# A change to a kernel

A Trainium2 kernel in Tile for eight cores. Each change is traced through the code before it is run; then its result is given, and at the end why.

## The inputs

From the reference program:

~~~python
kernel_name = 'mk_adj_preln_d2_adj_r2_2d1a14'
~~~

The reference program's inputs, by name, type and shape, before any split over the cores:

~~~text
x: bfloat16 [2048, 512]
adj: bfloat16 [2048, 2048]
L0_gnn_W_seq: bfloat16 [512, 512]
L0_gnn_a1: bfloat16 [32]
L0_gnn_a2: bfloat16 [32]
L0_gnn_W_out: bfloat16 [512, 512]
L0_gnn_b_out: bfloat16 [512]
L1_gnn_W: bfloat16 [8, 512, 64]
L1_gnn_a1: bfloat16 [8, 64]
L1_gnn_a2: bfloat16 [8, 64]
L1_gnn_W1: bfloat16 [256, 512]
L1_gnn_b1: bfloat16 [256]
L1_gnn_W2: bfloat16 [128, 256]
L1_gnn_b2: bfloat16 [128]
L1_gnn_W3: bfloat16 [256, 128]
L1_gnn_b3: bfloat16 [256]
L1_gnn_W4: bfloat16 [512, 256]
L1_gnn_b4: bfloat16 [512]
~~~

## The kernel

This version passes the check below. Lines that stand in the diff are not repeated here, as marked.

~~~python
from contextlib import ExitStack
import concourse.bass as bass
from concourse import mybir
BF = mybir.dt.bfloat16
F16 = mybir.dt.float16
F32 = mybir.dt.float32
U32 = mybir.dt.uint32
AL = mybir.AluOpType
AF = mybir.ActivationFunctionType
AX = mybir.AxisListType
N = 2048
D = 512
NC = 8
CL = 50.0
ALPHA = 0.2
ET = 5
EC = ET * 128
ZC = 80
NS0, NS1 = 32, 8
C0, C1 = NS0 * 8, NS1 * 8
CC = C0 + C1
def input_shard_spec():
    return {}
def kernel(tc, ins, outs):
    nc = tc.nc
    out = outs[0]
    pid = nc.partition_id()
# ... lines 28 to 37 stand in the diff
            return ps.tile(shape, dt, tag="ps", name=name)
        xs = cp.tile([128, 2, D], BF, name="xs")
# ... lines 40 to 52 stand in the diff
                nc.sync.dma_start(ac1[:, :, s], ins[nm][:, :].flatten().rearrange("(k p) -> p k", p=128))
        w1l = cp.tile([128, 4, 8, 64], BF, name="w1l")
        for k in range(4):
            nc.sync.dma_start(w1l[:, k], ins["L1_gnn_W"][:, k * 128:(k + 1) * 128, :].rearrange("h p d -> p h d"))
        wout = cp.tile([128, 4, D], BF, name="wout")
        nc.sync.dma_start(wout[:], ins["L0_gnn_W_out"][:, :].rearrange("(k p) d -> p k d", p=128))
        W1n = cp.tile([128, 2, 512], BF, name="W1n")
        nc.sync.dma_start(W1n[:], ins["L1_gnn_W1"][:, :].rearrange("(t p) k -> p t k", p=128))
        W2n = cp.tile([128, 1, 256], BF, name="W2n")
        nc.sync.dma_start(W2n[:, 0], ins["L1_gnn_W2"][:, :])
        W3n = cp.tile([128, 2, 128], BF, name="W3n")
        nc.sync.dma_start(W3n[:], ins["L1_gnn_W3"][:, :].rearrange("(t p) k -> p t k", p=128))
        W4n = cp.tile([128, 4, 256], BF, name="W4n")
        nc.sync.dma_start(W4n[:], ins["L1_gnn_W4"][:, :].rearrange("(t p) k -> p t k", p=128))
        bor = cp.tile([1, 512], BF, name="bor")
        nc.sync.dma_start(bor[:], ins["L0_gnn_b_out"][:].unsqueeze(0))
        b4b = cp.tile([128, 512], BF, name="b4b")
        nc.sync.dma_start(b4b[:], ins["L1_gnn_b4"][:].partition_broadcast(128))
        bcb = cp.tile([128, 5], BF, name="bcb")
# ... lines 72 to 161 stand in the diff
                for s in range(2):
                    nc.tensor.matmul(psc[:], lhsT=hT[:, k, sl], rhs=wa[:, k, s], start=(k == 0 and s == 0), stop=(k == 3 and s == 1))
# ... lines 164 to 287 stand in the diff
            g1 = big([128, CC], "g1")
            nc.tensor.matmul(g1[:], lhsT=Rk, rhs=csnz[:], start=True, stop=True)
            g2 = big([128, CC], "g2")
            nc.tensor.matmul(g2[:], lhsT=Rk, rhs=cand[:], start=True, stop=False)
            nc.tensor.matmul(g2[:], lhsT=Rk, rhs=hc1[:], start=False, stop=False)
# ... lines 293 to 333 stand in the diff
            nB = H * (dh + 1) - 272
            rc = wk.tile([128, 16], F32, tag="rc", name="rc")
            nc.vector.tensor_scalar(rc[:, 0:H], num[1][:, nB - H:nB], 1e-30, None, AL.max)
            rd = wk.tile([128, 16], F32, tag="rd", name="rd")
            nc.vector.reciprocal(rd[:, 0:H], rc[:, 0:H])
# ... lines 339 to 360 stand in the diff
                pt = sml([128, nk, 128], "pt", BF)
                for k in range(nk):
# ... lines 363 to 380 stand in the diff
                nc.tensor.matmul(po[:], lhsT=hidT[:, k, t * 128:(t + 1) * 128], rhs=wout[:, k], start=False, stop=(k == 3))
            ng = wk.tile([128, D], F32, tag="ng", name="ng")
# ... lines 383 to 420 stand in the diff
        nc.vector.tensor_copy(pay2[:, 0], hs[:])
# ... lines 422 to 438 stand in the diff
        nc.vector.tensor_scalar(mhl[:, :, 0], msum[:], 1.0 / N, None, AL.mult)
        nc.vector.scalar_tensor_tensor(mhl[:, :, 1], msum[:], 1.0 / N, mhl[:, :, 0], AL.mult, AL.subtract)
        pmr = sml([2, D], "pmr")
        for k in range(4):
            nc.tensor.matmul(pmr[:], lhsT=mhl[:, k], rhs=w1f[:, k], start=(k == 0), stop=(k == 3))
# ... lines 444 to 462 stand in the diff
                py = sml([128, 256], "py")
                for k in range(nk):
                    nc.tensor.matmul(py[:], lhsT=wt[:, k, m * 128:(m + 1) * 128], rhs=src[:, k], start=(k == 0), stop=(k == nk - 1))
                if m == 0:
                    nc.scalar.activation(y[:, m], py[:], AF.Relu, bias=bcf[:, bo + m:bo + m + 1])
                else:
                    nc.vector.tensor_scalar(y[:, m], py[:], bcf[:, bo + m:bo + m + 1], 0.0, AL.add, AL.max)
            return y
        y1 = ffn(W1T, encT, 4, 2, 0, "y1")
        y2 = ffn(W2T, y1, 2, 1, 2, "y2")
# ... lines 473 to 484 stand in the diff
~~~

## The check

Each version is built for the chip and then run in the instruction-level simulator with its race detector on. The run must end, and the outputs must be finite and agree with the reference within bounds. A version can fail by a data race, a semaphore race, a deadlock, NaN or inf, wrong values, a read of memory that it has not written, or a refusal by the build. The simulator fills memory that was never written with NaN and refuses most reads of bytes that still belong to an earlier tile. Tile gives a tile its slot at its first write; tiles of one tag take their slots in the order in which the code first writes them, while other ready work may be reordered; a deadlock over slots is found when the kernel is built.

## Change 1, to the kernel above

~~~diff
--- before.py
+++ after.py
@@ -28,10 +28,12 @@
     with ExitStack() as st:
         cp = st.enter_context(tc.tile_pool(name="const", bufs=1))
         wk = st.enter_context(tc.tile_pool(name="work", bufs=2))
-        pp = st.enter_context(tc.tile_pool(name="ptile", bufs=4))
+        pp = st.enter_context(tc.tile_pool(name="ptile", bufs=3))
         dp = st.enter_context(tc.tile_pool(name="dram", bufs=1, space=bass.MemoryType.DRAM))
         ps = st.enter_context(tc.tile_pool(name="ps", bufs=2, space=bass.MemoryType.PSUM))
         pb = st.enter_context(tc.tile_pool(name="pb", bufs=6, space=bass.MemoryType.PSUM))
+        ET_ = mybir.EngineType
+        st.enter_context(tc.manual_schedule(engines={ET_.DVE, ET_.Activation, ET_.PE, ET_.Pool}))
         def big(shape, name, dt=F32):
             return pb.tile(shape, dt, tag="big", name=name)
         def sml(shape, name, dt=F32):
@@ -40,13 +42,15 @@
         xv = ins["x"][:, :].rearrange("(t p c) d -> c p t d", t=2, c=NC)[bass.ds(pid, 1)].squeeze(0)
         nc.sync.dma_start(xs[:], xv)
         wseq = cp.tile([128, 4, D], BF, name="wseq")
-        nc.scalar.dma_start(wseq[:], ins["L0_gnn_W_seq"][:, :].rearrange("(k p) d -> p k d", p=128))
+        nc.sync.dma_start(wseq[:], ins["L0_gnn_W_seq"][:, :].rearrange("(k p) d -> p k d", p=128))
         ac0 = cp.tile([128, 2], BF, name="ac0")
         for s, nm in enumerate(("L0_gnn_a1", "L0_gnn_a2")):
             for q in range(4):
-                nc.sync.dma_start(ac0[32 * q:32 * q + 32, s:s + 1], ins[nm][:].unsqueeze(1))
+                nc.scalar.dma_start(ac0[32 * q:32 * q + 32, s:s + 1], ins[nm][:].unsqueeze(1))
         anat = cp.tile([128, 2, N], BF, name="anat")
-        nc.sync.dma_start(anat[:], ins["adj"][:, :].rearrange("(t p c) j -> c p t j", t=2, c=NC)[bass.ds(pid, 1)].squeeze(0))
+        av = ins["adj"][:, :].rearrange("(t p c) j -> c p t j", t=2, c=NC)[bass.ds(pid, 1)].squeeze(0)
+        for t in range(2):
+            nc.sync.dma_start(anat[:, t], av[:, t])
         ac1 = cp.tile([128, 4, 2], BF, name="ac1")
         with nc.allow_non_contiguous_dma(reason="column layout"):
             for s, nm in enumerate(("L1_gnn_a1", "L1_gnn_a2")):
@@ -72,90 +76,51 @@
         with nc.allow_non_contiguous_dma(reason="column layout"):
             for nm, o, n in (("L1_gnn_b1", 0, 2), ("L1_gnn_b2", 2, 1), ("L1_gnn_b3", 3, 2)):
                 nc.sync.dma_start(bcb[:, o:o + n], ins[nm][:].rearrange("(k p) -> p k", p=128))
-        ident = cp.tile([128, 128], BF, name="ident")
-        nc.gpsimd.memset(ident[:], 0.0)
-        nc.gpsimd.affine_select(out=ident[:], in_=ident[:], compare_op=AL.not_equal, fill=1.0, base=0, pattern=[[-1, 128]], channel_multiplier=1)
-        ones = cp.tile([128, 256], BF, name="ones")
-        nc.vector.memset(ones[:], 1.0)
-        mhalf = cp.tile([128, 1], F32, name="mhalf")
-        nc.vector.memset(mhalf[:], -0.5)
-        dum = cp.tile([128, 512], BF, name="dum")
-        nc.vector.memset(dum[:], 0.0)
-        warm = cp.tile([1, 1], F32, name="warm")
-        nc.scalar.activation(warm[:], ones[0:1, 0:1], AF.Exp)
-        dps = sml([128, 512], "dps")
-        for _ in range(14):
-            nc.tensor.matmul(dps[:], lhsT=dum[:, 0:128], rhs=dum[:], start=True, stop=True)
+        def iota(dst, pattern, base=0, cm=0):
+            nc.gpsimd.iota(dst, pattern=pattern, base=base, channel_multiplier=cm, allow_small_or_imprecise_dtypes=True)
         def blkdiag(H, name):
             dh = D // H
-            m = wk.tile([128, 4, H], BF, tag="bm", name="bm")
+            m = wk.tile([128, 4, H], BF, tag="bm" + name, name=name, bufs=1)
             nc.gpsimd.memset(m[:], 1.0)
             nc.gpsimd.affine_select(out=m[:], in_=m[:], compare_op=AL.is_ge, fill=0.0, base=0, pattern=[[128, 4], [-dh, H]], channel_multiplier=1)
             nc.gpsimd.affine_select(out=m[:], in_=m[:], compare_op=AL.is_ge, fill=0.0, base=dh - 1, pattern=[[-128, 4], [dh, H]], channel_multiplier=-1)
             return m
-        m0 = blkdiag(16, "m0")
-        bl0 = cp.tile([128, 4, 2, 16], BF, name="bl0")
-        for s in range(2):
-            nc.gpsimd.tensor_tensor(bl0[:, :, s], m0[:], ac0[:, s:s + 1].unsqueeze(2).to_broadcast([128, 4, 16]), AL.mult)
-        keyrow0 = cp.tile([128, N], BF, name="keyrow0")
-        nc.gpsimd.iota(keyrow0[:].rearrange("p (k s) -> p k s", s=NS0), pattern=[[1, N // NS0], [0, NS0]], base=1, channel_multiplier=0, allow_small_or_imprecise_dtypes=True)
-        keyi1 = cp.tile([128, N // NS1], F32, name="keyi1")
-        nc.gpsimd.iota(keyi1[:], pattern=[[1, N // NS1]], base=1, channel_multiplier=0, allow_small_or_imprecise_dtypes=True)
-        keyrow1 = cp.tile([128, N], BF, name="keyrow1")
-        nc.gpsimd.tensor_scalar(keyrow1[:].rearrange("p (k s) -> p k s", s=NS1), keyi1[:].unsqueeze(2).to_broadcast([128, N // NS1, NS1]), 0.25, None, AL.mult)
-        tri = cp.tile([128, 128], F32, name="tri")
-        nc.gpsimd.memset(tri[:], 1.0)
-        nc.gpsimd.affine_select(out=tri[:], in_=tri[:], compare_op=AL.is_gt, fill=0.0, base=0, pattern=[[1, 128]], channel_multiplier=-1)
-        hc1 = cp.tile([128, CC], BF, name="hc1")
-        nc.gpsimd.iota(hc1[:, 0:C0].rearrange("p (a b k) -> p a b k", b=8, k=8), pattern=[[0, 4], [64, 8], [0, 8]], base=0, channel_multiplier=0, allow_small_or_imprecise_dtypes=True)
-        nc.gpsimd.iota(hc1[:, C0:CC].rearrange("p (b k) -> p b k", k=8), pattern=[[64, 8], [0, 8]], base=512, channel_multiplier=0, allow_small_or_imprecise_dtypes=True)
-        hi2 = cp.tile([128, CC], F32, name="hi2")
-        nc.gpsimd.iota(hi2[:, 0:C0].rearrange("p (a b) -> p a b", b=64), pattern=[[1, 4], [0, 64]], base=-4, channel_multiplier=0, allow_small_or_imprecise_dtypes=True)
-        nc.gpsimd.iota(hi2[:, C0:CC], pattern=[[0, C1]], base=-1, channel_multiplier=0, allow_small_or_imprecise_dtypes=True)
-        hc2 = cp.tile([128, CC], BF, name="hc2")
-        nc.gpsimd.tensor_scalar(hc2[:], hi2[:], 0.25, None, AL.mult)
-        iotaz = cp.tile([128, ZC], F32, name="iotaz")
-        nc.gpsimd.iota(iotaz[:], pattern=[[1, ZC]], base=0, channel_multiplier=0, allow_small_or_imprecise_dtypes=True)
-        iotae = cp.tile([128, EC], F16, name="iotae")
-        nc.gpsimd.iota(iotae[:], pattern=[[1, EC]], base=0, channel_multiplier=0, allow_small_or_imprecise_dtypes=True)
-        iotap1 = cp.tile([128, ET], F32, name="iotap1")
-        nc.gpsimd.iota(iotap1[:], pattern=[[0, ET]], base=1, channel_multiplier=1, allow_small_or_imprecise_dtypes=True)
-        tilo = cp.tile([128, ET], F32, name="tilo")
-        nc.gpsimd.iota(tilo[:], pattern=[[128, ET]], base=0, channel_multiplier=0, allow_small_or_imprecise_dtypes=True)
-        zer = cp.tile([128, CC], BF, name="zer")
-        nc.gpsimd.memset(zer[:], 0.0)
-        m1 = blkdiag(8, "m1")
-        bl1 = cp.tile([128, 4, 2, 8], BF, name="bl1")
-        for s in range(2):
-            nc.gpsimd.tensor_tensor(bl1[:, :, s], m1[:], ac1[:, :, s:s + 1].to_broadcast([128, 4, 8]), AL.mult)
-        def transpose_rows(src_t, dst, t):
-            pt = sml([128, 4, 128], "pt", BF)
+        def tr4(src, name="pt"):
+            pt = sml([128, 4, 128], name, BF)
             for k in range(4):
-                nc.tensor.transpose(pt[:, k], src_t[:, k * 128:(k + 1) * 128], ident[:])
-            nc.scalar.copy(dst[:, :, t * 128:(t + 1) * 128], pt[:])
-        def fold_a(W, bl, H, name):
+                nc.tensor.transpose(pt[:, k], src[:, k * 128:(k + 1) * 128], ident[:])
+            return pt
+        def copy(eng, dst, src):
+            if eng is nc.scalar:
+                eng.copy(dst, src)
+            else:
+                eng.tensor_copy(dst, src)
+        def fold_t(W, k, eng):
+            pt = tr4(W[:, k])
+            wt = wk.tile([128, 4, 128], BF, tag="wt", name="wt", bufs=4)
+            copy(eng, wt[:], pt[:])
+            return wt
+        def fold_m(pw, wt, bl, k):
+            for o in range(4):
+                nc.tensor.matmul(pw[:, k], lhsT=wt[:, o], rhs=bl[:, o].rearrange("p s h -> p (s h)"), start=(o == 0), stop=(o == 3))
+        def fold_out(pw, H, name):
             wa = cp.tile([128, 4, 2, 2 * H], BF, name=name)
-            pw = big([128, 4, 2 * H], "pw")
-            for k in range(4):
-                pt = sml([128, 4, 128], "pt", BF)
-                for o in range(4):
-                    nc.tensor.transpose(pt[:, o], W[:, k, o * 128:(o + 1) * 128], ident[:])
-                wt = wk.tile([128, 4, 128], BF, tag="wt", name="wt")
-                nc.scalar.copy(wt[:], pt[:])
-                for o in range(4):
-                    nc.tensor.matmul(pw[:, k], lhsT=wt[:, o], rhs=bl[:, o].rearrange("p s h -> p (s h)"), start=(o == 0), stop=(o == 3))
             nc.scalar.copy(wa[:, :, 0], pw[:])
             nc.vector.tensor_tensor(wa[:, :, 1], pw[:], wa[:, :, 0], AL.subtract)
             return wa
-        def rstd(var, t, name):
-            rs = wk.tile([128, 1], F32, tag="rs", name="rs", bufs=4)
+        def rstd(var, name):
+            rs = cp.tile([128, 1], F32, name=name)
             ve = wk.tile([128, 1], F32, tag="ve", name="ve")
             nc.gpsimd.tensor_scalar(ve[:], var, 1e-5, None, AL.add)
             nc.gpsimd.tensor_tensor(rs[:], ve[:], mhalf[:], AL.pow)
             return rs
-        def payload(pay, rr, hT, W, wa, rs, t, H):
-            dh = D // H
-            HW = H * (dh + 1)
+        def stats(src):
+            bst = wk.tile([128, 6], F32, tag="bst", name="bst")
+            nc.vector.bn_stats(bst[:], src)
+            mv = wk.tile([128, 2], F32, tag="bmv", name="bmv")
+            nc.vector.bn_aggr(mv[:], bst[:])
+            return mv
+        def proj(hT, W, wa, t, H):
             sl = slice(t * 128, (t + 1) * 128)
             psc = sml([128, 2 * H], "psc")
             for k in range(4):
@@ -164,124 +129,216 @@
             pv = big([128, D], "pv")
             for k in range(4):
                 nc.tensor.matmul(pv[:], lhsT=hT[:, k, sl], rhs=W[:, k], start=(k == 0), stop=(k == 3))
+            return psc, pv
+        def payload(pay, rr, pr, rs, t, H):
+            psc, pv = pr
+            dh = D // H
+            HW = H * (dh + 1)
             sc = wk.tile([128, 32], F32, tag="sc", name="sc")
             nc.vector.tensor_scalar(sc[:, 0:2 * H], psc[:], rs[:], None, AL.mult)
-            bcl = wk.tile([128, 16], F32, tag="bcl", name="bcl")
-            nc.vector.tensor_scalar(bcl[:, 0:H], sc[:, H:2 * H], CL, -CL, AL.min, AL.max)
-            vf = wk.tile([128, 16], F32, tag="vf", name="vf")
-            nc.scalar.activation(vf[:, 0:H], bcl[:, 0:H], AF.Exp, scale=ALPHA)
-            nc.scalar.activation(pay[:, HW - H:HW], bcl[:, 0:H], AF.Exp, scale=ALPHA)
-            nc.scalar.activation(pay[:, HW:HW + H], bcl[:, 0:H], AF.Exp, scale=1 - ALPHA)
-            nc.vector.tensor_copy(pay[:, HW + H:HW + 2 * H], sc[:, H:2 * H])
-            nc.vector.tensor_tensor(pay[:, HW + 2 * H:HW + 3 * H], sc[:, H:2 * H], pay[:, HW + H:HW + 2 * H], AL.subtract)
-            nc.vector.scalar_tensor_tensor(pay[:, 0:D].rearrange("p (d h) -> p h d", h=H), pv[:].rearrange("p (h d) -> p h d", h=H), rs[:], vf[:, 0:H].unsqueeze(2).to_broadcast([128, H, dh]), AL.mult, AL.mult)
-            ac = wk.tile([128, 16], F32, tag="ac", name="ac")
-            nc.vector.tensor_scalar(ac[:, 0:H], sc[:, 0:H], -CL, None, AL.max)
-            nc.scalar.activation(rr[:, t], ac[:, 0:H], AF.Exp, scale=-(1 - ALPHA))
+            cl = wk.tile([128, 32], F32, tag="cl", name="cl")
+            nc.vector.tensor_scalar(cl[:, 0:2 * H], sc[:, 0:2 * H], CL, -CL, AL.min, AL.max)
+            vf = pay[:, HW - H:HW]
+            nc.scalar.activation(vf, cl[:, H:2 * H], AF.Exp, scale=ALPHA)
+            nc.scalar.activation(pay[:, HW:HW + 2 * H].rearrange("p (h u) -> p h u", u=2), cl[:, H:2 * H].unsqueeze(2).to_broadcast([128, H, 2]), AF.Exp, scale=1 - ALPHA)
+            nc.scalar.activation(rr[:, t], cl[:, 0:H], AF.Exp, scale=-(1 - ALPHA))
+            o = HW + 2 * H
+            nc.gpsimd.tensor_copy(pay[:, o:o + H], sc[:, H:2 * H])
+            nc.gpsimd.tensor_tensor(pay[:, o + H:o + 2 * H], sc[:, H:2 * H], pay[:, o:o + H], AL.subtract)
+            nc.vector.scalar_tensor_tensor(pay[:, 0:D].rearrange("p (d h) -> p h d", h=H), pv[:].rearrange("p (h d) -> p h d", h=H), rs[:], vf.unsqueeze(2).to_broadcast([128, H, dh]), AL.mult, AL.mult)
         def bcast(dst, src):
             with tc.collective(replica_groups=[list(range(NC))], shared_outs=[dst], sems=1) as cc:
                 (recv,) = cc.sems
-                cc.remote_dma_broadcast_einops(dst, src, remote_sem=recv, repeat="R p f -> S p R f" if dst.shape[0] == 128 else "R p f -> S R p f")
+                cc.remote_dma_broadcast_einops(dst, src, remote_sem=recv, repeat="R p f -> S p R f" if False else "R p f -> S R p f" if dst.shape[0] == NC else "R p f -> S p R f")
                 cc.wait_inc(recv, 16, acquire=[dst])
-        PW0 = 33 * 16 + 48
-        PW1 = 65 * 8 + 24
+        PW0 = 33 * 16 + 64
+        PW1 = 65 * 8 + 32
+        ident = cp.tile([128, 128], BF, name="ident")
+        nc.gpsimd.memset(ident[:], 0.0)
+        nc.gpsimd.affine_select(out=ident[:], in_=ident[:], compare_op=AL.not_equal, fill=1.0, base=0, pattern=[[-1, 128]], channel_multiplier=1)
+        m0 = blkdiag(16, "m0")
+        m1 = blkdiag(8, "m1")
+        dum = cp.tile([128, 512], BF, name="dum")
+        nc.vector.memset(dum[:], 0.0)
+        ones = cp.tile([128, 256], BF, name="ones")
+        nc.vector.memset(ones[:], 1.0)
+        mhalf = cp.tile([128, 1], F32, name="mhalf")
+        nc.vector.memset(mhalf[:], -0.5)
+        warm = cp.tile([1, 1], F32, name="warm")
+        nc.scalar.activation(warm[:], ones[0:1, 0:1], AF.Exp)
+        dps = sml([128, 512], "dps")
+        for _ in range(8):
+            nc.tensor.matmul(dps[:], lhsT=dum[:, 0:128], rhs=dum[:], start=True, stop=True)
         hT0 = cp.tile([128, 4, 256], BF, name="hT0")
-        rs0 = []
-        for t in range(2):
-            bst = wk.tile([128, 6], F32, tag="bst", name="bst")
-            nc.vector.bn_stats(bst[:], xs[:, t])
-            mv = wk.tile([128, 2], F32, tag="bmv", name="bmv")
-            nc.vector.bn_aggr(mv[:], bst[:])
+        rs0, hr0 = [], []
+        for t in range(2):
+            mv = stats(xs[:, t])
             hr = wk.tile([128, D], BF, tag="hr", name="hr")
             nc.vector.tensor_scalar(hr[:], xs[:, t], mv[:, 0:1], 0.0, AL.subtract, AL.max)
-            rs0.append(rstd(mv[:, 1:2], t, "rs0"))
-            transpose_rows(hr, hT0, t)
-        wa0 = fold_a(wseq, bl0, 16, "wa0")
+            hr0.append(hr)
+            rs0.append(rstd(mv[:, 1:2], f"rs0{t}"))
+        bl0 = cp.tile([128, 4, 2, 16], BF, name="bl0")
+        for s in range(2):
+            nc.gpsimd.tensor_tensor(bl0[:, :, s], m0[:], ac0[:, s:s + 1].unsqueeze(2).to_broadcast([128, 4, 16]), AL.mult)
+        pth = tr4(hr0[0])
+        nc.scalar.copy(hT0[:, :, 0:128], pth[:])
+        wts = [fold_t(wseq, 0, nc.scalar), fold_t(wseq, 1, nc.vector)]
+        pth = tr4(hr0[1])
+        nc.scalar.copy(hT0[:, :, 128:256], pth[:])
+        wts.append(fold_t(wseq, 2, nc.vector))
+        wts.append(fold_t(wseq, 3, nc.scalar))
+        pw = big([128, 4, 32], "pw")
+        for k in range(4):
+            fold_m(pw, wts[k], bl0, k)
+        wa0 = fold_out(pw, 16, "wa0")
+        keyrow0 = cp.tile([128, N], BF, name="keyrow0")
+        iota(keyrow0[:].rearrange("p (k s) -> p k s", s=NS0), [[1, N // NS0], [0, NS0]], base=1)
         r0 = cp.tile([128, 2, 16], BF, name="r0")
         ev0 = []
         tab0 = dp.tile([N, PW0], BF, name="tab0")
+        prj = [proj(hT0, wseq, wa0, t, 16) for t in range(2)]
         for t in range(2):
             pay = cp.tile([128, PW0], BF, name=f"pay0{t}")
-            payload(pay, r0, hT0, wseq, wa0, rs0[t], t, 16)
+            payload(pay, r0, prj[t], rs0[t], t, 16)
             ev = cp.tile([128, NC, PW0], BF, name=f"ev0{t}")
             bcast(ev[:], pay[:])
-            nc.sync.dma_start(tab0[:].rearrange("(r t p) w -> t p r w", t=2, p=128)[t], ev[:])
             ev0.append(ev)
+        for t in range(2):
+            nc.sync.dma_start(tab0[:].rearrange("(r t p) w -> t p r w", t=2, p=128)[t], ev0[t][:])
+        keyrow1 = cp.tile([128, N], BF, name="keyrow1")
+        iota(keyrow1[:].rearrange("p (k s) -> p k s", s=NS1), [[1, N // NS1], [0, NS1]], base=1)
+        tri = cp.tile([128, 128], F32, name="tri")
+        nc.gpsimd.memset(tri[:], 1.0)
+        nc.gpsimd.affine_select(out=tri[:], in_=tri[:], compare_op=AL.is_gt, fill=0.0, base=0, pattern=[[1, 128]], channel_multiplier=-1)
+        iotam = cp.tile([128, 128], F32, name="iotam")
+        iota(iotam[:].rearrange("p (a b) -> p a b", a=2), [[0, 2], [1, 64]])
+        iotax = cp.tile([128, 128], F32, name="iotax")
+        iota(iotax[:].rearrange("p (a b) -> p a b", a=8), [[0, 8], [1, 16]], base=64)
+        m8 = cp.tile([128, 8], F32, name="m8")
+        nc.gpsimd.memset(m8[:], 1.0)
+        nc.gpsimd.affine_select(out=m8[:], in_=m8[:], compare_op=AL.is_ge, fill=0.0, base=0, pattern=[[-16, 8]], channel_multiplier=1)
+        nc.gpsimd.affine_select(out=m8[:], in_=m8[:], compare_op=AL.is_ge, fill=0.0, base=15, pattern=[[16, 8]], channel_multiplier=-1)
+        hc1 = cp.tile([128, CC], BF, name="hc1")
+        iota(hc1[:, 0:C0].rearrange("p (a b k) -> p a b k", b=8, k=8), [[0, 4], [64, 8], [0, 8]])
+        iota(hc1[:, C0:CC].rearrange("p (b k) -> p b k", k=8), [[64, 8], [0, 8]], base=512)
+        hc2 = cp.tile([128, CC], BF, name="hc2")
+        for a in range(4):
+            nc.gpsimd.memset(hc2[:, a * 64:(a + 1) * 64], 0.25 * a - 1.0)
+        nc.gpsimd.memset(hc2[:, C0:CC], -0.25)
+        iotae = cp.tile([128, EC], F16, name="iotae")
+        iota(iotae[:], [[1, EC]])
+        iotap1 = cp.tile([128, ET], F32, name="iotap1")
+        iota(iotap1[:], [[0, ET]], base=1, cm=1)
+        tilo = cp.tile([128, ET], F32, name="tilo")
+        iota(tilo[:], [[128, ET]])
+        zer = cp.tile([128, CC], BF, name="zer")
+        nc.gpsimd.memset(zer[:], 0.0)
         xm1 = cp.tile([128, 2, D], F32, name="xm1")
-        nc.gpsimd.tensor_scalar(xm1[:], xs[:], -1.0, None, AL.add)
+        for t in range(2):
+            nc.gpsimd.tensor_scalar(xm1[:, t], xs[:, t], -1.0, None, AL.add)
+        Obf = cp.tile([128, 33, 16], BF, name="Obf")
+        nc.gpsimd.memset(Obf[:], 0.0)
+        Obx = cp.tile([128, 33, 16], BF, name="Obx")
+        bcf = cp.tile([128, 5], F32, name="bcf")
+        nc.gpsimd.tensor_copy(bcf[:], bcb[:])
+        bl1 = cp.tile([128, 4, 2, 8], BF, name="bl1")
+        for s in range(2):
+            nc.gpsimd.tensor_tensor(bl1[:, :, s], m1[:], ac1[:, :, s:s + 1].to_broadcast([128, 4, 8]), AL.mult)
         deg = cp.tile([128, 2], F32, name="deg")
         for t in range(2):
             dj = wk.tile([128, N], BF, tag="dj", name="dj", bufs=1)
             nc.scalar.activation(dj[:], anat[:, t], AF.Copy, accum_out=deg[:, t:t + 1])
+        cand = cp.tile([128, CC], BF, name="cand")
+        key0 = cp.tile([128, N], BF, name="key0")
+        nc.vector.tensor_tensor(key0[:], anat[:, 0], keyrow0[:], AL.mult)
+        for s in range(NS0):
+            nc.vector.max(cand[:, s * 8:(s + 1) * 8], key0[:].rearrange("p (k s) -> p s k", s=NS0)[:, s])
         z = cp.tile([128, 2], F32, name="z")
         nc.vector.tensor_scalar(z[:], deg[:], 0.0, None, AL.is_equal)
         zn = cp.tile([128, 1], F32, name="zn")
         nc.vector.tensor_tensor(zn[:], z[:, 0:1], z[:, 1:2], AL.add)
         pzo = sml([128, 1], "pzo")
         nc.tensor.matmul(pzo[:], lhsT=tri[:], rhs=zn[:], start=True, stop=True)
+        key1 = cp.tile([128, N], BF, name="key1")
+        nc.vector.tensor_tensor(key1[:], anat[:, 1], keyrow1[:], AL.mult)
         zoff = cp.tile([128, 2], F32, name="zoff")
         nc.vector.tensor_copy(zoff[:, 0:1], pzo[:])
         nc.vector.tensor_tensor(zoff[:, 1:2], pzo[:], z[:, 0:1], AL.add)
-        Z = cp.tile([128, 2, ZC], BF, name="Z")
-        for t in range(2):
-            nc.vector.tensor_scalar(Z[:, t], iotaz[:], zoff[:, t:t + 1], z[:, t:t + 1], AL.is_equal, AL.mult)
-        ZT = cp.tile([ZC, 2, 128], BF, name="ZT")
-        pz = sml([ZC, 2, 128], "pz", BF)
-        for t in range(2):
-            nc.tensor.transpose(pz[:, t], Z[:, t], ident[:])
-        nc.scalar.copy(ZT[:], pz[:])
-        zd = cp.tile([128, 2, 2], BF, name="zd")
-        nc.vector.tensor_copy(zd[:], z[:].unsqueeze(2).to_broadcast([128, 2, 2]))
-        zT2 = cp.tile([2, 2, 128], BF, name="zT2")
-        pz2 = sml([2, 2, 128], "pz2", BF)
-        for t in range(2):
-            nc.tensor.transpose(pz2[:, t], zd[:, t], ident[:])
-        nc.scalar.copy(zT2[:], pz2[:])
-        rzb = cp.tile([128, ZC, 16], BF, name="rzb")
+        Zm = cp.tile([128, 2, 128], BF, name="Zm")
+        Zx = cp.tile([128, 2, 128], BF, name="Zx")
+        for t in range(2):
+            nc.vector.tensor_scalar(Zm[:, t], iotam[:], zoff[:, t:t + 1], z[:, t:t + 1], AL.is_equal, AL.mult)
+            nc.vector.tensor_scalar(Zx[:, t], iotax[:], zoff[:, t:t + 1], z[:, t:t + 1], AL.is_equal, AL.mult)
+        rzb = cp.tile([128, 16, ZC], BF, name="rzb")
         for g in range(3):
             n = 6 if g < 2 else 4
             pr = sml([128, 6, ZC], "pr")
             for u in range(n):
                 h = g * 6 + u
                 for t in range(2):
-                    nc.tensor.matmul(pr[:, u], lhsT=r0[:, t, h:h + 1].to_broadcast([128, 128]), rhs=Z[:, t], start=(t == 0), stop=(t == 1))
-            nc.scalar.copy(rzb[:].rearrange("p z h -> p h z")[:, g * 6:g * 6 + n], pr[:, 0:n])
-        cand = cp.tile([128, CC], BF, name="cand")
-        key0 = cp.tile([128, N], BF, name="key0")
-        nc.vector.tensor_tensor(key0[:], anat[:, 0], keyrow0[:], AL.mult)
-        key1 = cp.tile([128, N], BF, name="key1")
-        nc.gpsimd.tensor_tensor(key1[:], anat[:, 1], keyrow1[:], AL.mult)
-        for s in range(NS0):
-            nc.vector.max(cand[:, s * 8:(s + 1) * 8], key0[:].rearrange("p (k s) -> p s k", s=NS0)[:, s])
+                    lh = r0[:, t, h:h + 1].to_broadcast([128, 128])
+                    nc.tensor.matmul(pr[:, u, 0:64], lhsT=lh, rhs=Zm[:, t, 0:64], start=(t == 0), stop=(t == 1))
+                for t in range(2):
+                    lh = r0[:, t, h:h + 1].to_broadcast([128, 128])
+                    nc.tensor.matmul(pr[:, u, 64:80], lhsT=lh, rhs=Zx[:, t, 0:16], start=(t == 0), stop=(t == 1))
+            nc.scalar.copy(rzb[:, g * 6:g * 6 + n], pr[:, 0:n])
+        ZT = cp.tile([128, 2, 2, 128], BF, name="ZT")
+        pz = sml([128, 4, 128], "pz", BF)
+        for t in range(2):
+            nc.tensor.transpose(pz[:, t], Zm[:, t], ident[:])
+            nc.tensor.transpose(pz[:, 2 + t], Zx[:, t], ident[:])
+        nc.scalar.copy(ZT[:].rearrange("p a t c -> p (a t) c"), pz[:])
+        zd = cp.tile([128, 2, 2], BF, name="zd")
+        nc.vector.tensor_copy(zd[:], z[:].unsqueeze(2).to_broadcast([128, 2, 2]))
+        zT2 = cp.tile([2, 2, 128], BF, name="zT2")
+        pz2 = sml([2, 2, 128], "pz2", BF)
+        for t in range(2):
+            nc.tensor.transpose(pz2[:, t], zd[:, t], ident[:])
+        nc.scalar.copy(zT2[:], pz2[:])
         for s in range(NS1):
             nc.vector.max(cand[:, C0 + s * 8:C0 + (s + 1) * 8], key1[:].rearrange("p (k s) -> p s k", s=NS1)[:, s])
+        Om = [big([128, 4, 66], "O") for _ in range(2)]
+        Ox = [big([128, 8, 33], "O") for _ in range(2)]
+        def chunk(jc):
+            t, c = jc // 8, jc % 8
+            ev = ev0[t]
+            P = pp.tile([128, 16, ZC], BF, tag="P", name="P")
+            nc.vector.tensor_tensor(P[:].rearrange("p h (y u) -> p h y u", u=2), rzb[:].rearrange("p h (y u) -> p h y u", u=2), ev[:, c, 528:560].rearrange("p (h u) -> p h u", u=2).unsqueeze(2).to_broadcast([128, 16, ZC // 2, 2]), AL.max)
+            vv = ev[:, c, 0:528].rearrange("p (d h) -> p h d", h=16)
+            for b in range(8):
+                nc.tensor.matmul(Om[b // 4][:, b % 4], lhsT=P[:, 2 * b:2 * b + 2, 0:64], rhs=vv[:, 2 * b:2 * b + 2], start=(jc == 0 and b % 4 == 0), stop=(jc == 15), skip_group_check=True)
+            for b in range(2):
+                nc.tensor.matmul(Ox[b][:], lhsT=P[:, 8 * b:8 * b + 8, 64:80], rhs=vv[:, 8 * b:8 * b + 8], start=(jc == 0), stop=(jc == 15))
+        nc.vector.tensor_scalar(cand[:, C0:CC], cand[:, C0:CC], 0.25, None, AL.mult)
         nz = cp.tile([128, CC], BF, name="nz")
         nc.vector.tensor_scalar(nz[:], cand[:], 0.0, None, AL.is_gt)
         cs = cp.tile([128, CC], BF, name="cs")
         nc.vector.tensor_tensor_scan(cs[:], nz[:], zer[:], 0.0, AL.add, AL.add)
-        csnz = cp.tile([128, CC], BF, name="csnz")
-        nc.vector.tensor_tensor(csnz[:], cs[:], nz[:], AL.mult)
         cnt = cp.tile([128, 1], F32, name="cnt")
         nc.vector.tensor_copy(cnt[:], cs[:, CC - 1:CC])
         poff = sml([128, 1], "poff")
         nc.tensor.matmul(poff[:], lhsT=tri[:], rhs=cnt[:], start=True, stop=True)
+        csnz = cp.tile([128, CC], BF, name="csnz")
+        nc.vector.tensor_tensor(csnz[:], cs[:], nz[:], AL.mult)
+        chunk(0)
         off = cp.tile([128, 2], F32, name="off")
         nc.vector.tensor_copy(off[:, 0:1], poff[:])
         nc.vector.tensor_tensor(off[:, 1:2], poff[:], cnt[:], AL.add)
-        ra = wk.tile([128, EC], BF, tag="ra", name="ra")
+        ra = wk.tile([128, EC], BF, tag="ra", name="ra", bufs=1)
         nc.vector.tensor_scalar(ra[:], iotae[:], off[:, 0:1], None, AL.is_ge)
+        offc = cp.tile([128, ET], BF, name="offc")
+        nc.vector.tensor_scalar(offc[:], tilo[:], -1.0, off[:, 0:1], AL.mult, AL.add)
         RE = cp.tile([128, EC], BF, name="RE")
         nc.vector.scalar_tensor_tensor(RE[:], iotae[:], off[:, 1:2], ra[:], AL.is_lt, AL.mult)
-        offc = cp.tile([128, ET], BF, name="offc")
-        nc.vector.tensor_scalar(offc[:], tilo[:], -1.0, off[:, 0:1], AL.mult, AL.add)
         ids = cp.tile([128, ET], F32, name="ids")
         S = cp.tile([128, ET, 2, 128], BF, name="S")
         te = cp.tile([128, 2, ET], F32, name="te")
         idx = cp.tile([128, ET], U32, name="idx")
+        rank = cp.tile([128, ET], F32, name="rank")
         prk = sml([128, ET], "prk")
         for k in range(ET):
             nc.tensor.matmul(prk[:, k:k + 1], lhsT=RE[:, k * 128:(k + 1) * 128], rhs=offc[:, k:k + 1], start=True, stop=True)
-        rank = cp.tile([128, ET], F32, name="rank")
+        chunk(1)
         nc.vector.tensor_tensor(rank[:], iotap1[:], prk[:], AL.subtract)
         for k in range(ET):
             Rk = RE[:, k * 128:(k + 1) * 128]
@@ -293,41 +350,43 @@
             nc.tensor.matmul(g2[:], lhsT=Rk, rhs=hc2[:], start=False, stop=True)
             g2s = wk.tile([128, CC], F32, tag="g2s", name="g2s")
             nc.scalar.copy(g2s[:], g2[:])
-            junk = wk.tile([128, CC], F32, tag="junk", name="junk")
+            chunk(2 + k)
+            junk = wk.tile([128, CC], F32, tag="junk", name="junk", bufs=1)
             nc.vector.scalar_tensor_tensor(junk[:], g1[:], rank[:, k:k + 1], g2s[:], AL.is_equal, AL.mult, accum_out=ids[:, k:k + 1])
         nc.vector.tensor_scalar(te[:, 1], ids[:], 512.0, None, AL.is_ge)
-        nc.vector.tensor_scalar(te[:, 0], te[:, 1], -1.0, 1.0, AL.mult, AL.add)
         idf = cp.tile([128, ET], F32, name="idf")
         nc.vector.scalar_tensor_tensor(idf[:], te[:, 1], -512.0, ids[:], AL.mult, AL.add)
         nc.vector.tensor_scalar(idx[:], idf[:], 4.0, None, AL.mult)
-        for k in range(ET):
-            pt = sml([128, 128], "pt2", BF)
-            nc.tensor.transpose(pt[:], RE[:, k * 128:(k + 1) * 128], ident[:])
-            for t in range(2):
-                nc.scalar.mul(S[:, k, t], pt[:], te[:, t, k:k + 1])
+        nc.vector.tensor_scalar(te[:, 0], te[:, 1], -1.0, 1.0, AL.mult, AL.add)
         def edge_r(rr, H, name):
             pr = sml([128, ET, 2 * H], "pre")
             for k in range(ET):
                 nc.tensor.matmul(pr[:, k], lhsT=RE[:, k * 128:(k + 1) * 128], rhs=rr[:].rearrange("p t h -> p (t h)"), start=True, stop=True)
-            re2 = wk.tile([128, 2, ET, 16], F32, tag="re2", name="re2")
+            re2 = wk.tile([128, 2, ET, 16], F32, tag="re2", name="re2", bufs=1)
             for t in range(2):
                 nc.vector.tensor_tensor(re2[:, t, :, 0:H], pr[:, :, t * H:(t + 1) * H], te[:, t].unsqueeze(2).to_broadcast([128, ET, H]), AL.mult)
             re = cp.tile([128, ET, H], BF, name=name)
             nc.vector.tensor_tensor(re[:], re2[:, 0, :, 0:H], re2[:, 1, :, 0:H], AL.add)
             return re
-        def edges(table, PW, re, H, num):
+        def gather(table, PW):
+            gts = []
+            for k in range(ET):
+                gt = wk.tile([128, PW0], BF, tag="gt", name="gt", bufs=ET)
+                nc.gpsimd.indirect_dma_start(out=gt[:, 0:PW], out_offset=None, in_=table, in_offset=bass.IndirectOffsetOnAxis(ap=idx[:, k:k + 1], axis=0))
+                gts.append(gt)
+            return gts
+        def edges(gts, re, H, num, k0=False):
             dh = D // H
             HW = H * (dh + 1)
             for k in range(ET):
-                gt = wk.tile([128, 576], BF, tag="gt", name="gt", bufs=5)
-                nc.gpsimd.indirect_dma_start(out=gt[:, 0:PW], out_offset=None, in_=table, in_offset=bass.IndirectOffsetOnAxis(ap=idx[:, k:k + 1], axis=0))
+                gt = gts[k]
                 w = wk.tile([128, 16], BF, tag="w", name="w")
-                nc.vector.tensor_tensor(w[:, 0:H], re[:, k], gt[:, HW:HW + H], AL.max)
+                nc.vector.tensor_tensor(w[:, 0:H], re[:, k], gt[:, HW:HW + 2 * H:2], AL.max)
                 wv = wk.tile([128, 528], BF, tag="wv", name="wv")
                 nc.vector.tensor_tensor(wv[:, 0:HW].rearrange("p (d h) -> p d h", h=H), gt[:, 0:HW].rearrange("p (d h) -> p d h", h=H), w[:, 0:H].unsqueeze(1).to_broadcast([128, dh + 1, H]), AL.mult)
                 for t in range(2):
-                    nc.tensor.matmul(num[t][0][:, 0:272], lhsT=S[:, k, t], rhs=wv[:, 0:272], start=(k == 0), stop=False)
-                    nc.tensor.matmul(num[t][1][:, 0:HW - 272], lhsT=S[:, k, t], rhs=wv[:, 272:HW], start=(k == 0), stop=False)
+                    nc.tensor.matmul(num[t][0][:, 0:272], lhsT=S[:, k, t], rhs=wv[:, 0:272], start=False, stop=(k == ET - 1))
+                    nc.tensor.matmul(num[t][1][:, 0:HW - 272], lhsT=S[:, k, t], rhs=wv[:, 272:HW], start=False, stop=(k == ET - 1))
         def normalise(num, H, dst):
             dh = D // H
             d0 = 272 // H
@@ -339,22 +398,9 @@
             dv = dst[:].rearrange("p (h d) -> p d h", h=H)
             for u, (lo, n) in enumerate(((0, d0), (d0, dh - d0))):
                 nc.vector.tensor_tensor(dv[:, lo:lo + n], num[u][:, 0:n * H].rearrange("p (d h) -> p d h", h=H), rd[:, 0:H].unsqueeze(1).to_broadcast([128, n, H]), AL.mult)
+        gts0 = gather(tab0[:], PW0)
         re0 = edge_r(r0, 16, "re0")
-        O = [big([ZC, 264], "O") for _ in range(2)]
-        for jc in range(16):
-            t, c = jc // 8, jc % 8
-            ev = ev0[t]
-            P = pp.tile([128, ZC, 16], BF, tag="P", name="P")
-            nc.vector.tensor_tensor(P[:], rzb[:], ev[:, c, 528:544].unsqueeze(1).to_broadcast([128, ZC, 16]), AL.max)
-            for h in range(16):
-                u, hh = h // 8, h % 8
-                nc.tensor.matmul(O[u][:, hh * 33:(hh + 1) * 33], lhsT=P[:, :, h], rhs=ev[:, c, 0:528].rearrange("p (d h) -> p h d", h=16)[:, h], start=(jc == 0 and hh == 0), stop=(jc == 15), skip_group_check=True)
-        Ob = cp.tile([ZC, 528], BF, name="Ob")
-        for u in range(2):
-            nc.scalar.copy(Ob[:].rearrange("z (d h) -> z h d", h=16)[:, u * 8:(u + 1) * 8], O[u][:].rearrange("z (h d) -> z h d", d=33))
-        num0 = [[big([128, 272], "num") for _ in range(2)] for _ in range(2)]
-        edges(tab0[:], PW0, re0, 16, num0)
-        wa1 = fold_a(w1l[:].rearrange("p k h d -> p k (h d)"), bl1, 8, "wa1")
+        chunk(7)
         def wT(src, nt, nk, name):
             dst = cp.tile([128, nk, nt * 128], BF, name=name)
             for t in range(nt):
@@ -363,18 +409,45 @@
                     nc.tensor.transpose(pt[:, k], src[:, t, k * 128:(k + 1) * 128], ident[:])
                 nc.scalar.copy(dst[:, :, t * 128:(t + 1) * 128], pt[:])
             return dst
+        for k in range(ET):
+            pt = sml([128, 128], "pt2", BF)
+            nc.tensor.transpose(pt[:], RE[:, k * 128:(k + 1) * 128], ident[:])
+            for t in range(2):
+                nc.scalar.mul(S[:, k, t], pt[:], te[:, t, k:k + 1])
+            chunk(8 + k)
+        w1f = w1l[:].rearrange("p k h d -> p k (h d)")
+        wts = []
+        for k in range(3):
+            wts.append(fold_t(w1f, k, nc.scalar))
+            chunk(13 + k)
+        wts.append(fold_t(w1f, 3, nc.scalar))
+        Obv = Obf[:].rearrange("p d (b u) -> p d b u", u=2)
+        for u in range(2):
+            for hh in range(2):
+                pp_ = slice(hh * 64, hh * 64 + 64)
+                nc.scalar.copy(Obv[pp_, :, 4 * u:4 * u + 4, hh].rearrange("p d b -> p b d"), Om[u][pp_, :, hh * 33:(hh + 1) * 33])
+        for u in range(2):
+            nc.vector.tensor_tensor(Obx[:, :, 8 * u:8 * u + 8].rearrange("p d h -> p h d"), Ox[u][:], m8[:].unsqueeze(2).to_broadcast([128, 8, 33]), AL.mult)
+        num0 = [[big([128, 272], "num") for _ in range(2)] for _ in range(2)]
+        for t in range(2):
+            for u, (lo, hi) in enumerate(((0, 272), (272, 528))):
+                nc.tensor.matmul(num0[t][u][:, 0:hi - lo], lhsT=ZT[:, 0, t], rhs=Obf[:].rearrange("p d h -> p (d h)")[:, lo:hi], start=True, stop=False)
+                nc.tensor.matmul(num0[t][u][:, 0:hi - lo], lhsT=ZT[:, 1, t], rhs=Obx[:].rearrange("p d h -> p (d h)")[:, lo:hi], start=False, stop=False)
+        edges(gts0, re0, 16, num0)
+        pw = big([128, 4, 16], "pw")
+        for k in range(4):
+            fold_m(pw, wts[k], bl1, k)
         hidT = cp.tile([128, 4, 256], BF, name="hidT")
         x1 = cp.tile([128, 2, D], F32, name="x1")
         hT1 = cp.tile([128, 4, 256], BF, name="hT1")
-        rs1 = []
-        rshl = []
-        hr1 = []
-        for t in range(2):
-            nc.tensor.matmul(num0[t][0][:], lhsT=ZT[:, t], rhs=Ob[:, 0:272], start=False, stop=True)
-            nc.tensor.matmul(num0[t][1][:, 0:256], lhsT=ZT[:, t], rhs=Ob[:, 272:528], start=False, stop=True)
+        rs1, hr1, pos, exs = [], [], [], []
+        for t in range(2):
             hid = wk.tile([128, D], BF, tag="hr", name="hid")
             normalise(num0[t], 16, hid)
-            transpose_rows(hid, hidT, t)
+            pth = tr4(hid)
+            nc.scalar.copy(hidT[:, :, t * 128:(t + 1) * 128], pth[:])
+        wa1 = fold_out(pw, 8, "wa1")
+        for t in range(2):
             po = big([128, D], "po")
             nc.tensor.matmul(po[:], lhsT=ones[0:1, 0:128], rhs=bor[:], start=True, stop=False)
             for k in range(4):
@@ -383,38 +456,39 @@
             nc.scalar.activation(ng[:], po[:], AF.Relu, scale=-1.0)
             ex = wk.tile([128, D], F32, tag="ex", name="ex")
             nc.scalar.activation(ex[:], ng[:], AF.Exp, scale=-1.0)
+            pos.append(po)
+            exs.append(ex)
+        for t in range(2):
             t1 = wk.tile([128, D], F32, tag="t1", name="t1")
-            nc.vector.scalar_tensor_tensor(t1[:], po[:], 0.0, xm1[:, t], AL.max, AL.add)
+            nc.vector.scalar_tensor_tensor(t1[:], pos[t][:], 0.0, xm1[:, t], AL.max, AL.add)
             sm = wk.tile([128, 1], F32, tag="sm", name="sm")
-            nc.vector.scalar_tensor_tensor(x1[:, t], t1[:], 0.0, ex[:], AL.add, AL.add, accum_out=sm[:])
+            nc.vector.scalar_tensor_tensor(x1[:, t], t1[:], 0.0, exs[t][:], AL.add, AL.add, accum_out=sm[:])
             mn = wk.tile([128, 1], F32, tag="mn", name="mn")
             nc.vector.tensor_scalar(mn[:], sm[:], 1.0 / D, None, AL.mult)
             hr = cp.tile([128, D], BF, name=f"hr1{t}")
             nc.vector.tensor_scalar(hr[:], x1[:, t], mn[:], 0.0, AL.subtract, AL.max)
             hr1.append(hr)
-            transpose_rows(hr, hT1, t)
-            bst = wk.tile([128, 6], F32, tag="bst", name="bst")
-            nc.vector.bn_stats(bst[:], x1[:, t])
-            mv = wk.tile([128, 2], F32, tag="bmv", name="bmv")
-            nc.vector.bn_aggr(mv[:], bst[:])
-            rs1.append(rstd(mv[:, 1:2], t, "rs1"))
-        w1f = w1l[:].rearrange("p k h d -> p k (h d)")
+            pth = tr4(hr)
+            nc.scalar.copy(hT1[:, :, t * 128:(t + 1) * 128], pth[:])
+            mv = stats(x1[:, t])
+            rs1.append(rstd(mv[:, 1:2], f"rs1{t}"))
         r1 = cp.tile([128, 2, 8], BF, name="r1")
         tab1 = dp.tile([N, PW1], BF, name="tab1")
+        prj = [proj(hT1, w1f, wa1, t, 8) for t in range(2)]
         for t in range(2):
             pay = cp.tile([128, PW1], BF, name=f"pay1{t}")
-            payload(pay, r1, hT1, w1f, wa1, rs1[t], t, 8)
+            payload(pay, r1, prj[t], rs1[t], t, 8)
             bcast(tab1[:].rearrange("(r t p) w -> t r p w", t=2, p=128)[t], pay[:])
-        re1 = edge_r(r1, 8, "re1")
-        pm = sml([128, 4, 2], "pm")
+        rhs_ = []
         for t in range(2):
             rh = wk.tile([128, 2], BF, tag="rh", name="rh")
             nc.vector.tensor_copy(rh[:, 0:1], rs1[t][:])
             nc.vector.tensor_tensor(rh[:, 1:2], rs1[t][:], rh[:, 0:1], AL.subtract)
-            rshl.append(rh)
+            rhs_.append(rh)
+        pm = sml([128, 4, 2], "pm")
         for k in range(4):
             for t in range(2):
-                nc.tensor.matmul(pm[:, k], lhsT=hr1[t][:, k * 128:(k + 1) * 128], rhs=rshl[t][:], start=(t == 0), stop=(t == 1))
+                nc.tensor.matmul(pm[:, k], lhsT=hr1[t][:, k * 128:(k + 1) * 128], rhs=rhs_[t][:], start=(t == 0), stop=(t == 1))
         hs = cp.tile([128, 4], F32, name="hs")
         nc.vector.tensor_reduce(hs[:], pm[:], AX.X, AL.add)
         pay2 = cp.tile([128, 2, 4], BF, name="pay2")
@@ -422,17 +496,11 @@
         nc.vector.tensor_tensor(pay2[:, 1], hs[:], pay2[:, 0], AL.subtract)
         mall = cp.tile([128, NC, 8], BF, name="mall")
         bcast(mall[:], pay2[:].rearrange("p s g -> p (s g)"))
+        re1 = edge_r(r1, 8, "re1")
         W1T = wT(W1n, 2, 4, "W1T")
         W2T = wT(W2n, 1, 2, "W2T")
         W3T = wT(W3n, 2, 1, "W3T")
         W4T = wT(W4n, 4, 2, "W4T")
-        bcf = cp.tile([128, 5], F32, name="bcf")
-        nc.gpsimd.tensor_copy(bcf[:], bcb[:])
-        num1 = [[big([128, 272], "num") for _ in range(2)] for _ in range(2)]
-        edges(tab1[:], PW1, re1, 8, num1)
-        x1b = cp.tile([128, 2, D], F32, name="x1b")
-        for t in range(2):
-            nc.gpsimd.tensor_tensor(x1b[:, t], x1[:, t], b4b[:], AL.add)
         msum = cp.tile([128, 4], F32, name="msum")
         nc.vector.tensor_reduce(msum[:], mall[:].rearrange("p r (s g) -> p g r s", s=2), AX.XY, AL.add)
         mhl = cp.tile([128, 4, 2], BF, name="mhl")
@@ -444,19 +512,31 @@
         mrow = cp.tile([2, 520], BF, name="mrow")
         nc.vector.memset(mrow[:, 512:520], 0.5)
         nc.scalar.copy(mrow[:, 0:512].rearrange("p (d h) -> p h d", h=8), pmr[:].rearrange("p (h d) -> p h d", h=8))
+        gts1 = gather(tab1[:], PW1)
+        x1b = cp.tile([128, 2, D], F32, name="x1b")
+        for t in range(2):
+            nc.gpsimd.tensor_tensor(x1b[:, t], x1[:, t], b4b[:], AL.add)
+        num1 = [[big([128, 272], "num") for _ in range(2)] for _ in range(2)]
+        for t in range(2):
+            nc.tensor.matmul(num1[t][0][:], lhsT=zT2[:, t], rhs=mrow[:, 0:272], start=True, stop=False)
+            nc.tensor.matmul(num1[t][1][:, 0:248], lhsT=zT2[:, t], rhs=mrow[:, 272:520], start=True, stop=False)
+        edges(gts1, re1, 8, num1)
         encT = cp.tile([128, 4, 256], BF, name="encT")
-        for t in range(2):
-            nc.tensor.matmul(num1[t][0][:], lhsT=zT2[:, t], rhs=mrow[:, 0:272], start=False, stop=True)
-            nc.tensor.matmul(num1[t][1][:, 0:248], lhsT=zT2[:, t], rhs=mrow[:, 272:520], start=False, stop=True)
+        hvs, exs = [], []
+        for t in range(2):
             hv = wk.tile([128, D], F32, tag="t1", name="hv")
             normalise(num1[t], 8, hv)
             ng = wk.tile([128, D], F32, tag="ng", name="ng")
             nc.scalar.activation(ng[:], hv[:], AF.Relu, scale=-1.0)
             ex = wk.tile([128, D], F32, tag="ex", name="ex")
             nc.scalar.activation(ex[:], ng[:], AF.Exp, scale=-1.0)
+            hvs.append(hv)
+            exs.append(ex)
+        for t in range(2):
             en = wk.tile([128, D], BF, tag="hr", name="en")
-            nc.vector.scalar_tensor_tensor(en[:], ex[:], -1.0, hv[:], AL.add, AL.max)
-            transpose_rows(en, encT, t)
+            nc.vector.scalar_tensor_tensor(en[:], exs[t][:], -1.0, hvs[t][:], AL.add, AL.max)
+            pth = tr4(en)
+            nc.scalar.copy(encT[:, :, t * 128:(t + 1) * 128], pth[:])
         def ffn(wt, src, nk, m_tiles, bo, name):
             y = cp.tile([128, m_tiles, 256], BF, name=name)
             for m in range(m_tiles):
@@ -473,12 +553,12 @@
         y3 = ffn(W3T, y2, 1, 2, 3, "y3")
         ob = cp.tile([128, 2, D], BF, name="ob")
         oall = [cp.tile([128, NC, D], BF, name=f"oall{t}") for t in range(2)]
+        ov = out[:, :].rearrange("(t p c) d -> t p c d", t=2, c=NC)
         for t in range(2):
             py = big([128, D], "py4")
             for k in range(2):
                 nc.tensor.matmul(py[:], lhsT=y3[:, k, t * 128:(t + 1) * 128], rhs=W4T[:, k], start=(k == 0), stop=(k == 1))
             nc.vector.tensor_tensor(ob[:, t], py[:], x1b[:, t], AL.add)
-        ov = out[:, :].rearrange("(t p c) d -> t p c d", t=2, c=NC)
-        for t in range(2):
             bcast(oall[t][:], ob[:, t])
+        for t in range(2):
             nc.sync.dma_start(ov[t], oall[t][:])
~~~

### Trace

1. The diff in order.
 - Pools: `ptile` goes from 4 to 3 buffers, and `manual_schedule` covers DVE, Activation, PE and Pool.
 - Loads: `wseq` and `ac0` swap queues, and `anat` loads in two halves.
 - Helpers: `tr4`, `fold_t/m/out`, `stats` and `proj` replace `transpose_rows` and `fold_a`. `payload` gets doubled columns, so PW0=592 and PW1=552.
 - Constants: `keyrow1` unscaled, `hc2` by memset, `iotam`, `iotax`, `m8`, `Obf`, `Obx`.
 - Zero-degree path: `Zm`/`Zx`, `rzb` as [128,16,80], `ZT` as [128,2,2,128], and `chunk` with `Om`, `Ox` in tag `big`.
 - Edges: `gather` is separate, and `num0`/`num1` start from the ZT and zT2 matmuls.
 - Tail: loops split, and the output broadcasts interleave with `ob`.

2. Slots of tag `big` (6) under a fixed engine order. Can a first write wait on a release that comes later in the code? `pw` takes 1 and is read by `fold_out`. The two `pv` then live together until `payload`. `chunk(0)` first writes `Om` twice and `Ox` twice, so 4 are held. `g1` and `g2` make 6. For k=1, `g1` needs the slot that k=0's `scalar.copy(g2s...)` or `junk` frees, and both precede it in the code. At k=4 it is the same. `num0` (4) follows the copies out of `Om` and the multiply out of `Ox`. `pw` makes 5, and `fold_out` and both `normalise` calls precede `po`. `num1` comes after `payload` has read both `pv`. No release lies behind its waiter.

3. Tag `ps` (2). `prj` makes two `psc`, both live, and nothing else is written in that tag before `payload` reads them. `poff` lives across `chunk(0)`, and `prk` across `chunk(1)`; `chunk` takes no `ps` slot. `pth` is copied before the next `tr4`. PSUM is 2+6 = 8 banks, as before.

4. Work tags. `wt` has 4 buffers for four live entries in `wts`. The first four are consumed by `fold_m` before the second set. `gt` has ET=5 buffers for five live gathers, and the second `gather` comes after `edges(gts0...)`. `hr`, `ex`, `rh` and `t1` hold at most two each. `P` has 3 buffers and one user per chunk. This closes for slots.

5. Accumulation in `Om`. One tile is 4·66·4 = 1056 B, padded to a bank. At jc=0, b=0 has `start`, clearing the bank's bits; b=1..3 have none. Does b=1 add to stale data? The Trainium skill's PSUM page states that a matmul without the flag overwrites where the bit is clear, and the flag clears the whole bank over the written quadrants. M is 2·64=128, so all four quadrants are cleared. b=4 starts `Om[1]`. For jc=7 and jc=15 every write adds. `Ox` starts once per bank: 8·33=264 columns, 1056 B.

6. Heads in the blocks. `Om[b//4]` rows are (hh, z<64) and columns (hh', d). The copy reads partitions `hh*64`.. and columns `hh*33`.., the diagonal blocks, into `Obv[..., 4*u:4*u+4, hh]`, head 2b+hh. Off-diagonal bytes of `Obf` come from the Pool memset to 0. `Ox` rows are (h, 16 z), and `m8[p,h]` is 1 for 16h ≤ p ≤ 16h+15. `Obx` is written for heads 0..7 and 8..15, all 528 columns, so its missing memset leaves no NaN.

7. Selectors. `iotam` is 0..63 twice, `iotax` 64..79 eight times, so `Zm` transposed hits rows m and 64+m, one carrying even heads and one odd. `Zx` hits eight rows, one per head of each half. `pz[:, 2+t]` lands at `ZT[:,1,t]` by "(a t)". Each head receives one nonzero row.

8. `rzb`: `pr` is 6·80·4=1920 B, one bank. The second group's `start` at columns 64:80 clears bits of 0:64, but that group has finished both t, and clearing leaves data. Columns 0..79 of n heads are written, and n are copied.

9. Payload columns. Layer 0: values 0:512, `vf` 512:528, pairs 528:560, hi/lo 560:592. `chunk` reads 528:560 as (h u), and the edges read `HW:HW+2*H:2`: 16 items, each head once. Layer 1: 520:536 pairs, hi/lo to 552. `vf` is now bf16, but the same rounded factor multiplies numerator and denominator, so the ratio keeps it consistent. The added upper clip at 50 only changes scores above 50.

10. Indices. `keyrow1` is 1..256, exact in bf16. After the maxima, `cand[:, C0:CC]` is multiplied by 0.25 in place, before `nz` and the `g2` matmuls. For a=3, b=2, k=10: 11+128+0.75−1 = 138.75, times 4 is 555 = 2·256+43, node 346 = 43·8+2. For the second half, 0.25(k+1)−0.25+512+64b gives k+256b after removing 512. Rows match "(r t p)" for both.

11. `num0`: the ZT matmuls have `start=True` on four separate tiles, 272 and 256 columns; the edges then add, and `stop` comes at k=4. `num1` does so with 272 and 248, and `mrow` is full before. Every column that `normalise` reads (up to 256 or 248 in half 1) has been written.

12. Ordering of tables. `tab0` stores follow both broadcasts and precede `gather(tab0...)` in the code; the broadcasts write `tab1` directly and precede `gather(tab1...)`. The skill's DMA page says a reader needs the earlier DMA's completion semaphore; the table is a tracked tile, so the dependency carries that wait. The `else` branch of `bcast` still selects "S R p f" for a first dimension of 8 and "S p R f" for 128.

13. Operands. Pool touches `sc`, `pay`, `xs`, `bcb` and `m0`, all SBUF. `Ox` times `m8` takes one PSUM input. All paired DVE SBUF inputs start at partition 0. `lhsT=P[:, 2b:2b+2, 0:64]` has two free dims with a gap; the skill's SBUF page describes operands as up to 4-D patterns, and its 128 columns fit the array. Closures such as `ident` and `mhalf` are defined before the first call. Space: 2.5 KiB leaves `ptile`, `wt` gains 2 KiB, and several buffers drop to one; growth is small.

14. Weighing. No step left an open fault. The riskiest access is the bankwide `start` shared by four `Om` blocks, closed by `start=(jc == 0 and b % 4 == 0)` on the first matmul of each bank. Next is the fixed order with six `big` slots, closed by the reads preceding each new first write. The remaining doubt is builder acceptance of the gapped stationary operand. The forecast is a pass.

Verdict before the run: it passes the check (chance of passing: 77 in 100).

### Result

The version was refused by the build.

~~~text
AssertionError: matmul: the stationary operand (lhsT) lowers to [[1280, 128], [80, 2], [1, 64]], which must be a [K, M] pattern with exactly one free dimension (got 3 dims including the partition dim); slice or rearrange lhsT so its free dims merge (the compiler back end: "RHS AP can only have one free dimension")
~~~

## Trying a fix

The message refuses a stationary operand of [[1280, 128], [80, 2], [1, 64]]. A row of `P`, a [128, 16, ZC] tile, holds 16·80 = 1280 elements, and `lhsT=P[:, 2 * b:2 * b + 2, 0:64]` takes 64 of each head's 80, so the two heads cannot merge into one free dimension. The change set this off with its head-major `P` and two-head blocks. Step 13 names this operand, but wrongly clears it by the general operand form. `P[:, 8 * b:8 * b + 8, 64:80]` has the same slip: [80, 8], [1, 16]. A repair has to supply 128 contiguous columns per block. Splitting the row into 16·64 main and 16·16 extra columns inside `chunk` does so, leaves `rzb` as it is and keeps the block matmuls.

~~~diff
--- before.py
+++ after.py
@@ -303,11 +303,12 @@
             t, c = jc // 8, jc % 8
             ev = ev0[t]
-            P = pp.tile([128, 16, ZC], BF, tag="P", name="P")
-            nc.vector.tensor_tensor(P[:].rearrange("p h (y u) -> p h y u", u=2), rzb[:].rearrange("p h (y u) -> p h y u", u=2), ev[:, c, 528:560].rearrange("p (h u) -> p h u", u=2).unsqueeze(2).to_broadcast([128, 16, ZC // 2, 2]), AL.max)
+            P = pp.tile([128, 16 * ZC], BF, tag="P", name="P")
+            for lo, n in ((0, 64), (64, 16)):
+                nc.vector.tensor_tensor(P[:, 16 * lo:16 * (lo + n)].rearrange("p (h y u) -> p h y u", h=16, u=2), rzb[:, :, lo:lo + n].rearrange("p h (y u) -> p h y u", u=2), ev[:, c, 528:560].rearrange("p (h u) -> p h u", u=2).unsqueeze(2).to_broadcast([128, 16, n // 2, 2]), AL.max)
             vv = ev[:, c, 0:528].rearrange("p (d h) -> p h d", h=16)
             for b in range(8):
-                nc.tensor.matmul(Om[b // 4][:, b % 4], lhsT=P[:, 2 * b:2 * b + 2, 0:64], rhs=vv[:, 2 * b:2 * b + 2], start=(jc == 0 and b % 4 == 0), stop=(jc == 15), skip_group_check=True)
+                nc.tensor.matmul(Om[b // 4][:, b % 4].rearrange("p (h d) -> p h d", d=33), lhsT=P[:, 128 * b:128 * (b + 1)], rhs=vv[:, 2 * b:2 * b + 2], start=(jc == 0 and b % 4 == 0), stop=(jc == 15), skip_group_check=True)
             for b in range(2):
-                nc.tensor.matmul(Ox[b][:], lhsT=P[:, 8 * b:8 * b + 8, 64:80], rhs=vv[:, 8 * b:8 * b + 8], start=(jc == 0), stop=(jc == 15))
+                nc.tensor.matmul(Ox[b][:], lhsT=P[:, 1024 + 128 * b:1024 + 128 * (b + 1)], rhs=vv[:, 8 * b:8 * b + 8], start=(jc == 0), stop=(jc == 15))
         nc.vector.tensor_scalar(cand[:, C0:CC], cand[:, C0:CC], 0.25, None, AL.mult)
         nz = cp.tile([128, CC], BF, name="nz")
~~~

Both stationary operands become one run of 128 columns. Main block b holds heads 2b and 2b+1 in order, and an extra block holds 8 heads of 16, so the rows of `Om` and `Ox` keep their meaning. The `Om` output is viewed as [128, 2, 33] to match its moving operand. The tile keeps 1280 elements, written fully by two maxima. The new risk is small; a second fault hidden behind the early refusal, in this large change, weighs more. Chance of passing: 73 in 100.

The patched version passed the check.

The run confirms that the build accepts both new stationary slices and that the check finds no second fault; the patched version was not run on a chip. For the check the patch cures the fault and adds no ordering device. It gives up the single maximum per chunk for two. The remark before the run that a repair has to supply 128 contiguous columns per block is stricter than the rule: any stationary operand that lowers to one free dimension meets it, a strided one too.

## Why change 1 failed

The deciding rule is in the message: a stationary operand is a [K, M] pattern with one free dimension. Two free dims, each of more than one element as here, merge only when the outer step equals the inner count times the inner step. Before the change `lhsT=P[:, :, h]`, on a tile of `[128, ZC, 16]`, met the rule: it had a step of 16, but only one free dimension.

On a chip. The build refuses this version, so no program exists and nothing reaches a chip.

The trace in hindsight. Step 13 is the false step. It reached the right operand, "has two free dims with a gap", and closed it with "operands as up to 4-D patterns, and its 128 columns fit the array". The SBUF page describes the encoding of operands in general, which does not settle how many dims the stationary operand may use. Step 14 repeated the error with "No step left an open fault"; it kept the doubt, "builder acceptance of the gapped stationary operand", and still forecast a pass.

The version before the change gave a hint: `lhsT=P[:, :, h]`, `lhsT=wt[:, o]` and `lhsT=hT[:, k, sl]` each have one free dim, though none of them states the rule. The gap alone was not the fault, since the first of these is strided too; the second free dim that cannot merge was.

Step 5's count of 264 columns in 1056 B and step 8's 1920 B hold, and the passing run found no second fault.

To carry over. When a change slices a plain (not `DoubleRow`) matmul's stationary operand across two free dims, compare the outer step with the extent of the inner run: if they differ the dims do not merge, and the build refuses such a stationary operand with more than one free dimension.
